# A change to a kernel

A Trainium2 kernel in Tile. Each change is traced through the code before it is run; then its result is given, and at the end why.

## The inputs

From the reference program:

~~~python
kernel_name = 'mk_gnn_preln_d4_gnn_r16_dd09b7'
~~~

The reference program's inputs, by name, type and shape:

~~~text
x: float32 [6250, 128]
src: int32 [106250]
dst: int32 [106250]
edge_type_500: int32 [106250]
L0_gnn_rel_emb: float32 [500, 128]
L0_gnn_W_neighbor: float32 [128, 128]
L0_gnn_loop_weight: float32 [128, 128]
L1_gnn_W_in: float32 [128, 256]
L1_gnn_b_in: float32 [256]
L1_gnn_router_W: float32 [3, 512, 8]
L1_gnn_router_b: float32 [3, 8]
L1_gnn_weak_W: float32 [3, 4, 256, 256]
L1_gnn_weak_b: float32 [3, 4, 256]
L1_gnn_strong_W1: float32 [3, 4, 256, 512]
L1_gnn_strong_b1: float32 [3, 4, 512]
L1_gnn_strong_W2: float32 [3, 4, 512, 256]
L1_gnn_strong_b2: float32 [3, 4, 256]
L1_gnn_conf_W: float32 [3, 256, 1]
L1_gnn_conf_b: float32 [3, 1]
L1_gnn_W_out: float32 [256, 128]
L1_gnn_b_out: float32 [128]
L2_gnn_W1: float32 [128, 128]
L2_gnn_b1: float32 [128]
L2_gnn_W2: float32 [128, 1]
L2_gnn_b2: float32 [1]
L2_gnn_W4: float32 [128, 128]
L2_gnn_b4: float32 [128]
L3_gnn_Wl: float32 [3, 128, 128]
L3_gnn_bl: float32 [3, 128]
L3_gnn_Wr: float32 [3, 128, 128]
~~~

## The kernel

This version passes the check below. Parts that the changes do not touch are left out, as marked.

~~~python
from contextlib import ExitStack
import concourse.bass as bass
import concourse.tile as tile
from concourse import mybir
from concourse.masks import make_identity
from concourse._compat import with_exitstack
F32 = mybir.dt.float32
BF16 = mybir.dt.bfloat16
F32R = mybir.dt.float32r
I32 = mybir.dt.int32
I16 = mybir.dt.int16
U8 = mybir.dt.uint8
# ... lines 13 to 19 left out
NP = NT * P
BW = 512
NBLK = 13
E = 106250
NCH = 832
# ... lines 25 to 30 left out
ATOT = NBLK * NP * BW
CTOT = NBLK * TYP * BW
# ... lines 33 to 38 left out
HALO = 48
# ... lines 40 to 43 left out
ABS = NP * BW + 8 * GE
TOPB = 11
# ... lines 46 to 54 left out
def windows_of(b):
    r = []
    for g in range(NWG):
        lo, hi = max(win(g), b * BW), min(win(g) + P, b * BW + blk_tiles(b) * P)
        if lo < hi:
            r.append((g, lo - b * BW, hi - b * BW, lo - win(g)))
# ... lines 61 to 65 left out
def regular_order(tc, i, pool, psum):
    nc = tc.nc
    row = pool.tile([P, NCH + HALO], I32, name="ck_row")
    nc.sync.dma_start(row, bass.AP(tensor=i["dst_ext"].tensor, offset=i["dst_ext"].offset + HALO,
# ... lines 70 to 79 left out
    nc.vector.tensor_tensor(t, row[:, 1:NCH + 1], row[:, :NCH], ALU.subtract)
    nc.vector.tensor_reduce(m[:, 0:1], t, AX.X, ALU.min)
    t = pool.tile([P, NCH], F32, name="ck_t2")
    nc.vector.tensor_tensor(t, row[:, HALO:], row[:, :NCH], ALU.subtract)
# ... lines 84 to 94 left out
    one = pool.tile([P, P], F32, name="ck_one")
    nc.vector.memset(one, 1.0)
    ps = psum.tile([P, 1], F32, name="ck_ps")
    nc.tensor.matmul(ps, one, bad, start=True, stop=True)
# ... lines 99 to 101 left out
def split3(nc, hi, mid, lo, x, pool, shape, tag):
    nc.scalar.copy(hi, x)
    r = pool.tile(shape, F32, name="split_r", tag=tag)
    nc.vector.tensor_tensor(r, x, hi, ALU.subtract)
    nc.scalar.copy(mid, r)
    nc.vector.tensor_tensor(lo, r, mid, ALU.subtract)
@with_exitstack
def regular_path(ctx: ExitStack, tc: tile.TileContext, i: dict, out: bass.AP):
    nc = tc.nc
    const = ctx.enter_context(tc.tile_pool(name="rconst", bufs=1))
    dram = ctx.enter_context(tc.tile_pool(name="rdram", bufs=1, space=bass.MemoryType.DRAM))
    small = ctx.enter_context(tc.tile_pool(name="rsmall", bufs=3))
    parts = [(0, TOPB), (TOPB, NBLK)]
    adjs = [dram.tile([(hi - lo) * ABS, 1], U8, name=f"adj2_{lo}") for lo, hi in parts]
    adj_v = [adjs[k][(b - lo) * ABS:(b - lo) * ABS + NP * BW].rearrange("(p t d) o -> p t (d o)", t=NT, p=P)
             for k, (lo, hi) in enumerate(parts) for b in range(lo, hi)]
    inv_d = dram.tile([2, NBLK * BW], F32, name="rinv_d")
# ... lines 119 to 160 left out
    with tc.tile_pool(name="gb", reuse_waits="tile", bufs=1) as gp:
        bias_rows(gbias, [(0, 1, slice(0, H), i["L1_gnn_b_in"][None, :]),
                          (1, 1, slice(0, D), i["L1_gnn_b_out"][None, :]),
                          (2, 1, slice(0, D), i["L2_gnn_b1"][None, :]),
                          (3, 1, slice(0, D), i["L2_gnn_b4"][None, :])], H, gp, "gb")
    deg_r = const.tile([P, NT], F32, name="rdeg_r")
    inv_r = const.tile([P, NT], F32, name="rinv_r")
    dloc = const.tile([P, NCH], F32, name="dloc")
    def layer_norm_relu(dst, src, pool):
        for c in range(7):
            sl = slice(7 * c, 7 * c + 7)
            s = small.tile([P, 7], F32, name="rln_s")
            nc.vector.tensor_reduce(s, src[:, sl, :], AX.X, ALU.add)
            nm = small.tile([P, 7], F32, name="rln_nm")
            nc.vector.tensor_scalar(nm, s, -1.0 / D, None, op0=ALU.mult)
            nc.vector.tensor_tensor(dst[:, sl, :], src[:, sl, :],
                                    nm[:, :, None].to_broadcast([P, 7, D]), ALU.add)
            sq = pool.tile([P, 7, D], F32, name="rln_sq", tag="ln_sq")
            nc.scalar.activation(sq, dst[:, sl, :], AF.Square)
            v = small.tile([P, 7], F32, name="rln_v")
            nc.vector.tensor_reduce(v, sq, AX.X, ALU.add)
            sd = small.tile([P, 7], F32, name="rln_sd")
            nc.scalar.activation(sd, v, AF.Sqrt, bias=eps_c, scale=1.0 / D)
            r = small.tile([P, 7], F32, name="rln_r")
            nc.vector.reciprocal(r, sd)
            nc.vector.scalar_tensor_tensor(dst[:, sl, :], dst[:, sl, :], 0.0,
                                           r[:, :, None].to_broadcast([P, 7, D]),
                                           op0=ALU.max, op1=ALU.mult)
    def rsqrt_clipped(dst, n2, n):
        c = small.tile([P, 4], F32, name="rrq_c")
        nc.vector.tensor_scalar(c[:, :n], n2, 1e-24, None, op0=ALU.max)
        s = small.tile([P, 4], F32, name="rrq_s")
        nc.scalar.activation(s[:, :n], c[:, :n], AF.Sqrt)
        nc.vector.reciprocal(dst, s[:, :n])
    def split_halves(hi, lo, x):
        nc.vector.tensor_copy(hi, x)
        nc.vector.tensor_tensor(lo, x, hi, ALU.subtract)
    def aggregate(b, pool, psum, rows2, ag, bufs, extra=()):
        w = blk_tiles(b) * P
        ps = psum.tile([P, BW], F32, tag="agg", name="ragg1")
        for g in range(0, NT, ag):
            n = min(ag, NT - g)
            a = pool.tile([P, ag, BW], U8, name="ra_in", tag="a_in", bufs=bufs)
            nc.sync.dma_start(a[:, :n], adj_v[b][:, g:g + n, :])
            ar = pool.tile([P, ag, BW], F32R, name="ra_r", tag="a_r", bufs=2 if ag > 4 else 3)
            m = (n * 4 + 6) // 7 if n > 4 else 2
            nc.vector.tensor_copy(ar[:, :min(m, n), :w], a[:, :min(m, n), :w])
            if n > m:
                nc.scalar.copy(ar[:, m:n, :w], a[:, m:n, :w])
            for k in range(n):
                for s in range(2):
                    nc.tensor.matmul(ps[:, :w], rows2[:, s, g + k, :], ar[:, k, :w], start=(g + k == 0 and s == 0),
                                     stop=(not extra and g + k == NT - 1 and s == 1))
        for k, (lhs, rhs) in enumerate(extra):
            for s in range(3):
                nc.tensor.matmul(ps[:, :w], lhs[:, s, :], rhs, start=False, stop=(k == len(extra) - 1 and s == 2))
        return ps, w
    def transposed(dst, rows, b, psum):
        nt = blk_tiles(b)
        p = psum.tile([P, 4, P], F32, tag="mm", name="rtr")
        for k in range(nt):
            nc.tensor.transpose(p[:, k, :], rows[:, 4 * b + k, :], ident)
        nc.scalar.copy(dst[:, :nt * P], p[:, :nt, :].rearrange("p t d -> p (t d)"))
    with ExitStack() as prep:
        def pool(name, bufs, **kw):
            return prep.enter_context(tc.tile_pool(name=name, reuse_waits="tile", bufs=bufs, **kw))
        big = pool("rbig0", 1)
        h = big.tile([P, NT, D], F32, name="rh0")
        nc.vector.memset(h[:, NT - 1, :], 0.0)
        nc.sync.dma_start(h[:, :NT - 1, :], rows_of(i["x"], 0, NT - 1))
        nc.sync.dma_start(h[:N - (NT - 1) * P, NT - 1, :], i["x"][(NT - 1) * P:N, :])
        pp = pool("rprep", 1)
        p2 = pool("rprep2", 2)
        zn = NT * BW // 4
        zero = pp.tile([P, zn // 4], F32, name="rzero")
# ... lines 236 to 243 stand in the diff
        with tc.tile_pool(name="rcols", reuse_waits="tile", bufs=1) as cp:
            dst_c = cp.tile([P, NWG, WG], I32, name="rdst_c")
            nc.sync.dma_start(dst_c.rearrange("p g k -> p (g k)"), i["dst_cols"])
            typ_c = cp.tile([P, NCH], I32, name="rtyp_c")
            nc.sync.dma_start(typ_c, i["typ_cols"])
            base = cp.tile([P, NWG, WG], I32, name="rbase")
            nc.gpsimd.iota(base, pattern=[[241, NWG], [0, WG]], base=0, channel_multiplier=0)
            nc.vector.tensor_scalar(base, base, 3, None, op0=ALU.logical_shift_right)
            nc.vector.tensor_scalar(base, base, -49.0, 0.0, op0=ALU.add, op1=ALU.max)
            nc.vector.tensor_scalar(base, base, float(NP - P), None, op0=ALU.min)
            nc.vector.tensor_tensor(dloc.rearrange("p (g k) -> p g k", k=WG), dst_c, base, ALU.subtract)
            nc.vector.tensor_copy(typ_f, typ_c)
        rel3 = pp.tile([P, TYT, 3, D], BF16, name="rel3")
        with tc.tile_pool(name="rrel", reuse_waits="tile", bufs=1) as rp:
            rel = rp.tile([P, TYT, D], F32, name="rrel")
            nc.vector.memset(rel[:, TYT - 1, :], 0.0)
            nc.sync.dma_start(rel[:, :TYT - 1, :], rows_of(i["L0_gnn_rel_emb"], 0, TYT - 1))
# ... lines 261 to 267 stand in the diff
        nc.sync.dma_start(wn, i["L0_gnn_W_neighbor"])
        wl = pp.tile([P, D], F32, name="rwl0")
        nc.sync.dma_start(wl, i["L0_gnn_loop_weight"])
        lp = pool("rl0", 2)
        ps_c = pool("ps_c", 1, space=bass.MemoryType.PSUM)
        ps_a = pool("ps_a0", 2, space=bass.MemoryType.PSUM)
        ps_m = pool("ps_m0", 2, space=bass.MemoryType.PSUM)
        iota_t = pp.tile([P, TYP], I16, name="iota_t")
        nc.gpsimd.iota(iota_t, pattern=[[1, TYP]], base=0, channel_multiplier=0)
        trash = pp.tile([P, 8 * GJ], I32, name="rtrash")
        nc.gpsimd.iota(trash, pattern=[[P, 8 * GJ]], base=0, channel_multiplier=1)
        wpg = GE // (WG * P)
        span = [(win(wpg * g) // BW, (win(wpg * g + wpg - 1) + P - 1) // BW) for g in range(NG)]
        ixs = pp.tile([P, 2, NG, GJ], I32, name="ixs")
        cnt = pp.tile([P, NG, GJ], U8, name="rcnt")
        QG = 4
        quarter = {}
        def keys_of(q):
            w = []
            for nm in ("src", "dst"):
                t = p2.tile([P, QG, GW], I32, name=f"w_{nm}")
                e = i[f"{nm}_ext"]
                nc.scalar.dma_start(t, bass.AP(tensor=e.tensor, offset=e.offset + q * QG * GE,
                                             ap=[[GJ, P], [GE, QG], [1, GW]]))
                w.append(t)
            ws, wd = w
            low = p2.tile([P, QG, GW], I32, name="w_low")
            nc.vector.tensor_scalar(low, wd, BW - 1, None, op0=ALU.bitwise_and)
            key = p2.tile([P, QG, GW], F32, name="w_key")
            nc.vector.scalar_tensor_tensor(key, low, 8192.0, ws, op0=ALU.mult, op1=ALU.add)
            own = slice(HALO, HALO + GJ)
            t1 = p2.tile([P, QG, GJ], I32, name="w_t1")
            nc.vector.tensor_scalar(t1, wd[:, :, own], 9, None, op0=ALU.logical_shift_right)
            t2 = p2.tile([P, QG, GJ], I32, name="w_t2")
            nc.vector.tensor_scalar(t2, ws[:, :, own], P - 1, None, op0=ALU.bitwise_and)
            t4 = p2.tile([P, QG, GJ], I32, name="w_t4")
            nc.vector.tensor_scalar(t4, ws[:, :, own], 7, None, op0=ALU.logical_shift_right)
            t5 = p2.tile([P, QG, GJ], I32, name="w_t5")
            nc.vector.scalar_tensor_tensor(t5, t2, float(NT), t4, op0=ALU.mult, op1=ALU.add)
            quarter[q] = (key, t1, t5, low)
        def places(s):
            q, r = divmod(s, QG)
            if q not in quarter:
                keys_of(q)
            key, blk, row, low = quarter[q]
            k = key[:, r, :]
            around = bass.AP(tensor=k.tensor, offset=k.offset, ap=[k.ap[0], [1, GJ], [1, 2 * HALO + 1]])
            eq = p2.tile([P, GJ, 2 * HALO + 1], BF16, name="req")
            nc.vector.tensor_tensor(eq, around, key[:, r, HALO:HALO + GJ][:, :, None].to_broadcast(
                [P, GJ, 2 * HALO + 1]), ALU.is_equal)
            v = p2.tile([P, GJ], F32, name="rv")
            nc.vector.tensor_reduce(v, eq[:, :, :HALO], AX.X, ALU.add)
            n = p2.tile([P, GJ], F32, name="rn")
            nc.vector.tensor_reduce(n, eq[:, :, HALO:], AX.X, ALU.add)
            nc.vector.tensor_copy(cnt[:, s, :], n)
            lo, hi = span[s]
            for k, (b0, b1) in enumerate(parts):
                if hi < b0 or lo >= b1:
                    continue
                end = min(hi + 1, b1) - b0
                m = p2.tile([P, GJ], I32, name="rfirst")
                if lo < b0 or hi >= b1:
                    f = p2.tile([P, GJ], F32, name="rinpart")
                    nc.vector.tensor_scalar(f, blk[:, r, :], float(TOPB), 1.0,
                                            op0=ALU.is_lt if k else ALU.is_ge, op1=ALU.mult)
                    nc.vector.tensor_tensor(f, f, v, ALU.add)
                    nc.vector.tensor_scalar(m, f, 0.5, -1.0, op0=ALU.is_lt, op1=ALU.mult)
                else:
                    nc.vector.tensor_scalar(m, v, 0.5, -1.0, op0=ALU.is_lt, op1=ALU.mult)
                rel = p2.tile([P, GJ], I32, name="rrel_b")
                nc.vector.tensor_scalar(rel, blk[:, r, :], float(b0), float(ABS // BW),
                                        op0=ALU.subtract, op1=ALU.mult)
                nc.vector.tensor_tensor(rel, rel, row[:, r, :], ALU.add)
                ix = p2.tile([P, GJ], I32, name="rix")
                nc.vector.scalar_tensor_tensor(ix, rel, 9, low[:, r, HALO:HALO + GJ],
                                               op0=ALU.logical_shift_left, op1=ALU.bitwise_or)
                tr = p2.tile([P, GJ], I32, name="rtr")
                nc.vector.tensor_scalar(tr, trash[:, s % 8 * GJ:(s % 8 + 1) * GJ], (end - 1) * ABS + NP * BW, None,
                                        op0=ALU.bitwise_or)
                nc.vector.tensor_tensor(ix, ix, tr, ALU.bitwise_xor)
                nc.vector.tensor_tensor(ix, ix, m, ALU.bitwise_and)
                nc.vector.tensor_tensor(ixs[:, k, s, :], ix, tr, ALU.bitwise_xor)
        def scatter(s):
            lo, hi = span[s]
            for k, (b0, b1) in enumerate(parts):
                if hi < b0 or lo >= b1:
                    continue
                end = min(hi + 1, b1) - b0
                for j in range(GJ):
                    d = nc.gpsimd.indirect_dma_start(
                        out=adjs[k][0:end * ABS],
                        out_offset=bass.IndirectOffsetOnAxis(ap=ixs[:, k, s, j:j + 1], axis=0),
# ... lines 360 to 365 stand in the diff
            nonlocal scattered
            while scattered >= reach[b][0]:
                scatter(scattered)
                scattered -= 1
        h2r = pp.tile([P, 2, NT, D], F32R, name="h02")
        with tc.high_priority():
            for g in reversed(range(NG)):
                places(g)
        prepare(NBLK - 1)
        layer_norm_relu(h, h, p2)
        for g in range(0, NT, 7):
            split_halves(h2r[:, 0, g:g + 7], h2r[:, 1, g:g + 7], h[:, g:g + 7])
        def mm_tile(shape, name):
            return ps_m.tile(shape, F32, tag="mm", name=name)
        for b in reversed(range(NBLK)):
            nt = blk_tiles(b)
            ts = slice(4 * b, 4 * b + nt)
            w = nt * P
            prepare(max(b - 1, 0))
            xb = lp.tile([P, 4, D], F32, name="rxb0")
            full = min(nt, NT - 1 - 4 * b)
            if full < nt:
                nc.vector.memset(xb[:, full], 0.0)
                nc.scalar.dma_start(xb[:N - (NT - 1) * P, full], i["x"][(NT - 1) * P:N, :])
            if full:
                nc.scalar.dma_start(xb[:, :full], rows_of(i["x"], 4 * b, full))
            ct = ps_c.tile([P, TYT, BW], F32, name="ct")
            wins = windows_of(b)
            for n, (g, lo, hi, off) in enumerate(wins):
                oht = lp.tile([P, WG, TYP], BF16, name="oht")
                ohd = lp.tile([P, WG, P], BF16, name="ohd")
                for k in range(WG):
                    c = g * WG + k
                    nc.vector.tensor_scalar(oht[:, k, :], iota_t, typ_f[:, c:c + 1], None, op0=ALU.is_equal)
                    nc.vector.tensor_scalar(ohd[:, k, :], iota_b, dloc[:, c:c + 1], None, op0=ALU.is_equal)
                    for q in range(TYT):
                        nc.tensor.matmul(ct[:, q, lo:hi], oht[:, k, q * P:(q + 1) * P],
                                         ohd[:, k, off:off + hi - lo], start=(n == 0 and k == 0),
                                         stop=(n == len(wins) - 1 and k == WG - 1), skip_group_check=True)
            ty = lp.tile([P, TYT, BW], BF16, name="rty")
            for q in range(TYT):
                (nc.scalar.copy if q % 2 else nc.vector.tensor_copy)(ty[:, q, :w], ct[:, q, :w])
            p_dg = mm_tile([P, BW], "rdg")
            for k in range(TYT):
                nc.tensor.matmul(p_dg[:, :w], ones_b, ty[:, k, :w], start=(k == 0), stop=(k == TYT - 1))
            dg = lp.tile([P, BW], F32, name="rdgs", bufs=1)
            nc.vector.tensor_scalar(dg[:, :w], p_dg[:, :w], 1.0, None, op0=ALU.max)
            iv = lp.tile([P, BW], F32, name="riv", bufs=1)
            nc.vector.reciprocal(iv[:, :w], dg[:, :w])
            nc.scalar.dma_start(inv_d[0:1, b * BW:b * BW + w], iv[0:1, :w])
            ind = lp.tile([P, BW], F32, name="rind", bufs=1)
            nc.vector.tensor_scalar(ind[:, :w], p_dg[:, :w], 1.0, None, op0=ALU.min)
            nc.scalar.dma_start(inv_d[1:2, b * BW:b * BW + w], ind[0:1, :w])
            p_dr = mm_tile([P, 4], "rdr")
            for t in range(nt):
                for k in range(TYT):
                    nc.tensor.matmul(p_dr[:, t:t + 1], ty[:, k, t * P:(t + 1) * P], ones_b[:, 0:1],
                                     start=(k == 0), stop=(k == TYT - 1))
            nc.vector.tensor_copy(deg_r[:, ts], p_dr[:, :nt])
            dm = small.tile([P, 4], F32, name="rdm")
            nc.vector.tensor_scalar(dm[:, :nt], p_dr[:, :nt], 1.0, None, op0=ALU.max)
            nc.vector.reciprocal(inv_r[:, ts], dm[:, :nt])
            dsq = small.tile([P, 4], F32, name="rdsq")
            nc.scalar.activation(dsq[:, :nt], dm[:, :nt], AF.Sqrt)
# ... lines 430 to 435 stand in the diff
                                  zero[:, :n * XW])
                tc.keep_in_program_order(d)
            ag = lp.tile([P, BW], F32, name="rag")
            nc.vector.tensor_copy(ag[:, :w], ps[:, :w])
            hT = lp.tile([P, BW], F32, name="rhT0")
            transposed(hT, h, b, ps_m)
            pn = mm_tile([P, 4, D], "rpn")
            pl = mm_tile([P, 4, D], "rpl")
            for t in range(nt):
                nc.tensor.matmul(pn[:, t, :], ag[:, t * P:(t + 1) * P], wn, start=True, stop=True)
                nc.tensor.matmul(pl[:, t, :], hT[:, t * P:(t + 1) * P], wl, start=True, stop=True)
            r = lp.tile([P, 4, D], F32, name="rr0", bufs=1)
            nc.vector.tensor_tensor(r[:, :nt, :], pn[:, :nt, :],
                                    dis[:, :nt][:, :, None].to_broadcast([P, nt, D]), ALU.mult)
            nc.vector.tensor_tensor(r[:, :nt, :], r[:, :nt, :], pl[:, :nt, :], ALU.add)
            nc.vector.scalar_tensor_tensor(xb[:, :nt], r[:, :nt, :], 0.0, xb[:, :nt],
                                           op0=ALU.max, op1=ALU.add)
            nc.scalar.dma_start(rows_of(x_d[0], 4 * b, nt), xb[:, :nt])
    l1 = ExitStack()
    wp = l1.enter_context(tc.tile_pool(name="rl1w", reuse_waits="tile", bufs=1))
    w_in = wp.tile([P, H], F32, name="rw_in")
    nc.sync.dma_start(w_in, i["L1_gnn_W_in"])
    w_out = wp.tile([P, 2, D], F32, name="rw_out")
    nc.sync.dma_start(w_out, rows_of(i["L1_gnn_W_out"], 0, 2))
    b_in = wp.tile([P, 2], F32, name="rb_in")
    nc.sync.dma_start(b_in, i["b_in_cols"])
    tri = wp.tile([P, P], BF16, name="tri")
    nc.vector.tensor_scalar(tri, iota_f, iota_p, None, op0=ALU.is_gt)
    ecap = wp.tile([P, 8, 8], F32, name="ecap")
    nc.gpsimd.iota(ecap, pattern=[[0, 8], [NP, 8]], base=0, channel_multiplier=0,
                   allow_small_or_imprecise_dtypes=True)
    token = wp.tile([P, NT], F32, name="token")
    nc.gpsimd.iota(token, pattern=[[P, NT]], base=0, channel_multiplier=1,
                   allow_small_or_imprecise_dtypes=True)
    spot = wp.tile([P, 4], F32, name="spot")
    nc.gpsimd.iota(spot, pattern=[[P, 4]], base=0, channel_multiplier=1,
                   allow_small_or_imprecise_dtypes=True)
    def first_step(l, r2, h1, ap, ps_a, ps_m, rt, bias, total):
        def mm_tile(shape, name):
            return ps_m.tile(shape, F32, tag="mm", name=name)
        nh = 2 if l else 1
        def inputs(b):
            nt = blk_tiles(b)
            w = nt * P
            hT = ap.tile([P, 2, BW], F32, name="rhT1", bufs=2)
            if l == 0:
                old = ap.tile([P, 4, H], F32, name="rold", tag="old", bufs=2)
                xT = ap.tile([P, BW], F32, name="rxT")
                transposed(xT, h1, b, ps_m)
                for f in range(2):
                    pb = mm_tile([P, BW], "rpb")
                    nc.tensor.matmul(pb[:, :w], w_in[:, f * P:(f + 1) * P], xT[:, :w], start=True, stop=True)
                    nc.scalar.activation(hT[:, f, :w], pb[:, :w], AF.Identity, bias=b_in[:, f:f + 1])
                for t in range(nt):
                    pr = mm_tile([P, H], "rpr")
                    nc.tensor.matmul(pr, xT[:, t * P:(t + 1) * P], w_in, start=True, stop=False)
                    nc.tensor.matmul(pr, sel(0), gbias, start=False, stop=True)
                    nc.scalar.copy(old[:, t, :], pr)
                nc.sync.dma_start(rows_of(hf_d, 4 * b, nt), old[:, :nt])
            else:
                old = olds[b]
                for f in range(2):
                    p = mm_tile([P, 4, P], "rtr1")
                    for t in range(nt):
                        nc.tensor.transpose(p[:, t, :], old[:, t, f * P:(f + 1) * P], ident)
                    nc.scalar.copy(hT[:, f, :w], p[:, :nt, :].rearrange("p t d -> p (t d)"))
            return hT
        def aggregated(b, ps, iv):
            nt = blk_tiles(b)
            w = nt * P
            ag = ap.tile([P, 2, BW], F32, name="rag1", tag="ag", bufs=2)
            if l:
                nc.vector.tensor_tensor(ag[:, :, :w], ps[:, :, :w], iv[:, None, :w].to_broadcast([P, 2, w]), ALU.mult)
                return ag
            izf = ap.tile([P, BW], F32, name="izf")
            nc.sync.dma_start(izf[:, :w], bcast_rows(inv_d, NBLK * BW + b * BW, w))
# ... lines 512 to 521 left out
        def rest(b, hT, ag):
# ... lines 523 to 547 left out
            for k in range(2):
# ... lines 549 to 556 left out
                lo = small.tile([P, 4], F32, name=f"rlo{k}")
                nc.vector.tensor_reduce(lo[:, :nt], c[:, :nt], AX.X, ALU.min)
                m = mask[:, :nt, k, :]
                nc.vector.tensor_tensor(m, c[:, :nt], lo[:, :nt][:, :, None].to_broadcast([P, nt, 8]),
# ... lines 561 to 583 left out
            nc.tensor.matmul(pk[:, :n, :], tri, mj[:, :n, :], start=True, stop=False)
            nc.tensor.matmul(pk[:, :n, :], ones_b, ahead[:, :n, :], start=False, stop=True)
            yield
            for k in range(2):
                nc.vector.tensor_tensor(xs[k][:, :nt, H], sgo[:, k, :nt], sgo[:, 2, :nt], ALU.mult)
                nc.vector.tensor_copy(xs[k][:, :nt, H + 1], token[:, 4 * b:4 * b + nt])
            pl = small.tile([P, 8, 8], F32, name="rplace")
            nc.vector.tensor_tensor(pl[:, :n], pk[:, :n, :], ecap[:, :n], ALU.add)
            nc.vector.tensor_tensor(pl[:, :n], pl[:, :n], mj[:, :n, :], ALU.mult)
            plf = small.tile([P, 8], F32, name="rplf")
            nc.vector.tensor_reduce(plf[:, :n], pl[:, :n], AX.X, ALU.add)
            pli = small.tile([P, 8], I32, name="rpli")
            nc.vector.tensor_copy(pli[:, :n], plf[:, :n])
            for t in range(nt):
                for k in range(2):
                    d = nc.gpsimd.indirect_dma_start(
                        out=list_d[:], out_offset=bass.IndirectOffsetOnAxis(ap=pli[:, 2 * t + k:2 * t + k + 1], axis=0),
                        in_=xs[k][:, t, :], in_offset=None)
                    tc.declare_no_dep(d.ins, group=f"list{l}", reason="places are distinct")
                    tc.add_to_no_dep_group(f"list{l}", d.ins)
            yield
        olds = {}
        loads = [(b, g) for b in range(NBLK) for g in range(0, NT, AG1)]
        tiles = []
        def load(n):
            if n < len(loads):
                b, g = loads[n]
                c = min(AG1, NT - g)
                a = ap.tile([P, AG1, BW], U8, name="ra_in", tag="a_in", bufs=4)
                nc.sync.dma_start(a[:, :c], adj_v[b][:, g:g + c, :])
                tiles.append(a)
        def rows(k):
            nt = blk_tiles(k)
            ts = slice(4 * k, 4 * k + nt)
            res = ap.tile([P, 4, XW], F32, name="rres", tag=f"x{k % 2}", bufs=2)
            (nc.scalar if k % 2 else nc.sync).dma_start(res[:, :nt, :H], rows_of(hf_d, 4 * k, nt))
            nc.scalar.copy(r2[:, 0, ts, :], res[:, :nt, :H])
            nc.vector.tensor_tensor(r2[:, 1, ts, :], res[:, :nt, :H], r2[:, 0, ts, :], ALU.subtract)
        for n in range(3):
            load(n)
        pending = None
        for b in range(NBLK):
            nt = blk_tiles(b)
            w = nt * P
            if l:
                olds[b] = ap.tile([P, 4, H], F32, name="rold", tag="old", bufs=2)
                nc.scalar.dma_start(olds[b][:, :nt], rows_of(hf_d, 4 * b, nt))
            iv = ap.tile([P, BW], F32, name="riv1", bufs=2)
            nc.sync.dma_start(iv[:, :w], bcast_rows(inv_d, b * BW, w))
            ps = ps_a.tile([P, nh, BW], F32, tag="agg", name=f"ragg{nh}")
            hT = None
            for n, g in enumerate(range(0, NT, AG1)):
                c = min(AG1, NT - g)
                if l and b == 0:
                    rows(n)
                load(len(tiles))
                a = tiles[b * ((NT + AG1 - 1) // AG1) + n]
                ar = ap.tile([P, AG1, BW], F32R, name="ra_r", tag="a_r", bufs=3)
                m = 2 + n % 2 if c == AG1 else c
                nc.vector.tensor_copy(ar[:, :m, :w], a[:, :m, :w])
                if m < c:
                    nc.scalar.copy(ar[:, m:c, :w], a[:, m:c, :w])
                for k in range(c):
                    for h_ in range(nh):
                        for s in range(2):
                            nc.tensor.matmul(ps[:, h_, :w], r2[:, s, g + k, h_ * P:(h_ + 1) * P], ar[:, k, :w],
                                             start=(g + k == 0 and s == 0), stop=(g + k == NT - 1 and s == 1))
                if n == 1:
                    hT = inputs(b)
                elif n > 2 and pending is not None:
                    next(pending, None)
            for _ in pending or ():
                pass
            pending = rest(b, hT, aggregated(b, ps, iv))
        for _ in pending:
            pass
        return total
    def second_step(l, count, cnt_f, bp, ps_t, ps_1, ps_2, b1, bias, weights):
        slots = [(bp.tile([P, 4, XW], F32, name=f"row{k}"), bp.tile([P, 2, BW], F32, name=f"at{k}")) for k in range(5)]
        def rows_t(e, g):
            n = min(4, NT - 4 * g)
            row, at = slots[e % 2 if g == 0 else 2 + g % 3]
            nc.sync.dma_start(row[:, :n], rows_of(list_d, e * NT + 4 * g, n))
            for f in range(2):
                p = ps_t.tile([P, 4, P], F32, name="rtr3")
                for t in range(n):
                    nc.tensor.transpose(p[:, t, :], row[:, t, f * P:(f + 1) * P], ident)
                (nc.scalar.copy if f else nc.vector.tensor_copy)(
                    at[:, f, :n * P], p[:, :n, :].rearrange("p t d -> p (t d)"))
            return row, at
        def group(e, g, row, at):
            n = min(4, NT - 4 * g)
            w = n * P
            off = small.tile([P, 4], F32, name="roff")
            nc.vector.tensor_scalar(off, spot, cnt_f[:, e:e + 1], float(-4 * P * g), op0=ALU.subtract, op1=ALU.is_ge)
            to = bp.tile([P, 4], I32, name="rto", bufs=3)
            nc.vector.scalar_tensor_tensor(off, spot, float(NP), off, op0=ALU.add, op1=ALU.mult)
            nc.vector.tensor_tensor(to[:, :n], off[:, :n], row[:, :n, H + 1], ALU.max)
            y = bp.tile([P, 4, H], F32, name="ry", bufs=3)
            nxt = None
            if e >= NE:
                st1, st2 = weights[e]
                sh = []
                for f in range(4):
                    p1 = ps_1.tile([P, BW], F32, name="rp1")
                    for k in range(2):
                        nc.tensor.matmul(p1[:, :w], st1[:, k, f * P:(f + 1) * P], at[:, k, :w],
                                         start=(k == 0), stop=(k == 1))
                    s = bp.tile([P, BW], F32, name="rsh", bufs=5)
                    nc.scalar.activation(s[:, :w], p1[:, :w], AF.Relu, bias=b1[:, e - NE, f:f + 1])
                    sh.append(s)
                if 4 * (g + 1) < NT:
                    nxt = rows_t(e, g + 1)
                for t in range(n):
                    p2_ = ps_2.tile([P, H], F32, name="rp2")
                    for f in range(4):
                        nc.tensor.matmul(p2_, sh[f][:, t * P:(t + 1) * P], st2[:, f, :], start=(f == 0), stop=False)
                    nc.tensor.matmul(p2_, sel(e // 2), bias[:, (e % 2) * H:(e % 2 + 1) * H], start=False, stop=True)
                    nc.vector.tensor_scalar(y[:, t, :], p2_, row[:, t, H:H + 1], None, op0=ALU.mult)
            else:
                wk = weights[e]
                for t in range(n):
                    p2_ = ps_2.tile([P, H], F32, name="rp2")
                    for k in range(2):
                        nc.tensor.matmul(p2_, at[:, k, t * P:(t + 1) * P], wk[:, k, :], start=(k == 0), stop=False)
                    nc.tensor.matmul(p2_, sel(e // 2), bias[:, (e % 2) * H:(e % 2 + 1) * H], start=False, stop=True)
                    nc.scalar.activation(y[:, t, :], p2_, AF.Relu, scale=row[:, t, H:H + 1])
                if 4 * (g + 1) < NT:
                    nxt = rows_t(e, g + 1)
            for t in range(n):
                d = nc.gpsimd.indirect_dma_start(
                    out=hf_d[:], out_offset=bass.IndirectOffsetOnAxis(ap=to[:, t:t + 1], axis=0),
                    in_=y[:, t, :], in_offset=None, compute_op=ALU.add)
                tc.declare_no_dep(d.ins, group=f"y{l}{e}", reason="places are distinct")
                tc.add_to_no_dep_group(f"y{l}{e}", d.ins)
            return nxt
        def cascade(e, g, row, at):
            with tc.If(count[e] > 4 * P * g):
# ... lines 722 to 728 stand in the diff
            cascade(e, 0, *first)
            first = ahead
    for l in range(NL):
        rt = wp.tile([P, 4, 9], F32, name="rrt", bufs=2)
        nc.vector.memset(rt, 0.0)
        nc.sync.dma_start(rt[:, :, 0:8], rows_of(i["L1_gnn_router_W"][l], 0, 4))
        nc.sync.dma_start(rt[:, 0:2, 8:9], rows_of(i["L1_gnn_conf_W"][l], 0, 2))
        b1 = wp.tile([P, NE, 4], F32, name="rb1", bufs=2)
        nc.sync.dma_start(b1, i["strong_b1_cols"][l].rearrange("p (e f) -> p e f", e=NE))
        bias = wp.tile([P, BW], BF16, name="rbias", bufs=2)
        bias_rows(bias, [
            (0, 2, slice(0, BW), i["L1_gnn_weak_b"][l].rearrange("(a e) f -> a (e f)", a=2)),
            (2, 2, slice(0, BW), i["L1_gnn_strong_b2"][l].rearrange("(a e) f -> a (e f)", a=2)),
            (4, 1, slice(0, 8), i["L1_gnn_router_b"][l:l + 1, :]),
            (4, 1, slice(8, 9), i["L1_gnn_conf_b"][l:l + 1, :])], BW, wp, "bs")
        with tc.tile_pool(name=f"rl1r{l}", reuse_waits="tile", bufs=1) as rp, tc.tile_pool(name=f"rl1a{l}", reuse_waits="tile", bufs=1) as ap, \
                tc.tile_pool(name=f"ps_a1{l}", reuse_waits="tile", bufs=2, space=bass.MemoryType.PSUM) as ps_a, \
                tc.tile_pool(name=f"ps_m1{l}", reuse_waits="tile", bufs=4, space=bass.MemoryType.PSUM) as ps_m:
            h1 = None
            r2 = rp.tile([P, 2, NT, H if l else D], F32R, name=f"r2{l}")
            if l == 0:
                h1 = rp.tile([P, NT, D], F32, name="rh1")
                for g in range(0, NT, 7):
                    nc.sync.dma_start(h1[:, g:g + 7], rows_of(x_d[0], g, 7))
                layer_norm_relu(h1, h1, ap)
                for g in range(0, NT, 7):
                    split_halves(r2[:, 0, g:g + 7], r2[:, 1, g:g + 7], h1[:, g:g + 7])
            total = wp.tile([P, 8], BF16, name="rtotal0", bufs=2)
            nc.vector.memset(total, 0.0)
            total = first_step(l, r2, h1, ap, ps_a, ps_m, rt, bias, total)
            pc = ps_m.tile([P, 8], F32, tag="mm", name="rpc")
            nc.tensor.matmul(pc, ones_b, total, start=True, stop=True)
            cnt_f = wp.tile([P, 8], F32, name="cnt_f", bufs=2)
            nc.vector.tensor_copy(cnt_f, pc)
            cnt_i = wp.tile([P, 8], I32, name="cnt_i", bufs=2)
            nc.vector.tensor_copy(cnt_i, pc)
        _, count = nc.values_load_multi_w_load_instructions(
            cnt_i[0:1, :], skip_runtime_bounds_check_because="lengths of lists of at most NP rows")
        with tc.tile_pool(name=f"rl1b{l}", reuse_waits="tile", bufs=1) as bp, \
                tc.tile_pool(name=f"ps_t{l}", reuse_waits="tile", bufs=2, space=bass.MemoryType.PSUM) as ps_t, \
                tc.tile_pool(name=f"ps_1{l}", reuse_waits="tile", bufs=3, space=bass.MemoryType.PSUM) as ps_1, \
                tc.tile_pool(name=f"ps_2{l}", reuse_waits="tile", bufs=3, space=bass.MemoryType.PSUM) as ps_2:
            weights = {}
            for e in range(NE):
                st1 = bp.tile([P, 2, 2 * H], F32, name=f"st1_{e}")
                nc.scalar.dma_start(st1, rows_of(i["L1_gnn_strong_W1"][l, e], 0, 2))
                st2 = bp.tile([P, 4, H], F32, name=f"st2_{e}")
                nc.scalar.dma_start(st2, rows_of(i["L1_gnn_strong_W2"][l, e], 0, 4))
                weights[NE + e] = st1, st2
            for e in range(NE):
                wk = bp.tile([P, 2, H], F32, name=f"wk_{e}")
                nc.scalar.dma_start(wk, rows_of(i["L1_gnn_weak_W"][l, e], 0, 2))
                weights[e] = wk
            second_step(l, count, cnt_f, bp, ps_t, ps_1, ps_2, b1, bias, weights)
    with tc.tile_pool(name="rl1c", reuse_waits="tile", bufs=2) as lp, \
            tc.tile_pool(name="ps_m1c", reuse_waits="tile", bufs=4, space=bass.MemoryType.PSUM) as ps_m:
        for b in range(NBLK):
            nt = blk_tiles(b)
            w = nt * P
            res = lp.tile([P, 4, H], F32, name="rres", bufs=4)
            nc.sync.dma_start(res[:, :nt], rows_of(hf_d, 4 * b, nt))
            oT = lp.tile([P, 2, BW], F32, name="roT")
            for f in range(2):
                p = ps_m.tile([P, 4, P], F32, tag="mm", name="rtr4")
                for t in range(nt):
                    nc.tensor.transpose(p[:, t, :], res[:, t, f * P:(f + 1) * P], ident)
                nc.scalar.copy(oT[:, f, :w], p[:, :nt, :].rearrange("p t d -> p (t d)"))
            xb = lp.tile([P, 4, D], F32, name="rxb")
            nc.scalar.dma_start(xb[:, :nt, :], rows_of(x_d[0], 4 * b, nt))
            po = ps_m.tile([P, 4, D], F32, tag="mm", name="rpo")
            for t in range(nt):
                for f in range(2):
                    nc.tensor.matmul(po[:, t, :], oT[:, f, t * P:(t + 1) * P], w_out[:, f, :],
                                     start=(f == 0), stop=False)
                nc.tensor.matmul(po[:, t, :], sel(1), gbias[:, :D], start=False, stop=True)
# ... lines 804 to 811 left out
    with tc.tile_pool(name="rl2", reuse_waits="tile", bufs=1) as cp:
# ... lines 813 to 824 left out
        with tc.tile_pool(name="rl2n", reuse_waits="tile", bufs=2) as lp, \
                tc.tile_pool(name="ps_m2", reuse_waits="tile", bufs=8, space=bass.MemoryType.PSUM) as ps_m:
            layer_norm_relu(h2, x, lp)
            for b in range(NBLK):
# ... lines 829 to 856 left out
        with tc.tile_pool(name="rl2e", reuse_waits="tile", bufs=3) as ep, \
# ... lines 858 to 860 left out
            spans = [windows_of(b) for b in range(NBLK)]
            for g in range(NWG):
# ... lines 863 to 891 left out
                for b in range(NBLK):
# ... lines 893 to 895 left out
                    _, lo, hi, off = mine[0]
# ... lines 897 to 900 left out
                    for k in range(WG):
                        rhs = ohw[:, k, off:off + hi - lo]
                        nc.tensor.matmul(am[:, lo:hi], ss[:, k, 0:D], rhs, start=(first and k == 0),
                                         stop=(last and k == WG - 1), skip_group_check=True)
                        nc.tensor.matmul(aw[:, lo:hi], ones, rhs, start=(first and k == 0),
# ... lines 906 to 919 left out
    with tc.tile_pool(name="rl3", reuse_waits="tile", bufs=2) as lp, \
# ... lines 921 to 936 left out
        for l in range(NL):
# ... lines 938 to 941 left out
            for b in range(NBLK):
# ... lines 943 to 1006 left out
def general_path(ctx: ExitStack, tc: tile.TileContext, i: dict, out: bass.AP):
    nc = tc.nc
    const = ctx.enter_context(tc.tile_pool(name="const", bufs=1))
    dram = ctx.enter_context(tc.tile_pool(name="dram", bufs=1, space=bass.MemoryType.DRAM))
# ... lines 1011 to 1016 left out
    adj = dram.tile([ATOT + P, 1], F32, name="adj")
    typ = dram.tile([CTOT + P, 1], F32, name="typ")
    inv_d = dram.tile([2, NBLK * BW], F32, name="inv_d")
# ... lines 1020 to 1024 left out
    adj_v = adj[0:ATOT].rearrange("(b t p d) o -> b t p (d o)", b=NBLK, t=NT, p=P)
    typ_v = typ[0:CTOT].rearrange("(b t p d) o -> b t p (d o)", b=NBLK, t=TYT, p=P)
# ... lines 1027 to 1075 left out
    def aggregate(b, pool, rows, nh, extra=()):
# ... lines 1077 to 1079 left out
        for g in range(0, NT, AG):
            n = min(AG, NT - g)
            a = pool.tile([P, AG, BW], F32, name="a_in", tag="a_in", bufs=3)
            nc.sync.dma_start(a[:, :n, :w], adj_v[b, g:g + n, :, :w].rearrange("t p d -> p t d"))
# ... lines 1084 to 1101 left out
    with tc.tile_pool(name="prep", bufs=1) as pp, tc.tile_pool(name="prep2", bufs=2) as p2:
        zn = NBLK * BW // 2
        zero = pp.tile([P, zn], F32, name="zero")
        nc.gpsimd.memset(zero, 0.0)
        typ_z = typ[0:CTOT].rearrange("(n p f) o -> n p (f o)", p=P, f=zn)
        for k in range(CTOT // (P * zn)):
            nc.sync.dma_start(typ_z[k], zero)
        nc.sync.dma_start(typ[CTOT:].rearrange("(p f) o -> p (f o)", p=P), zero[:, :1])
        nc.sync.dma_start(adj[ATOT:].rearrange("(p f) o -> p (f o)", p=P), zero[:, :1])
        adj_z = adj[0:ATOT].rearrange("(n p f) o -> n p (f o)", p=P, f=zn)
        for k in range(ATOT // (P * zn)):
            (nc.sync if k % 2 else nc.scalar).dma_start(adj_z[k], zero)
        az = (NT + 1) * (D + 1) // 2
        for a in acc_d:
            for k in range(2):
                nc.sync.dma_start(a.rearrange("(k p f) d -> k p (f d)", k=2, p=P)[k], zero[:, :az])
# ... lines 1118 to 1149 left out
        for b in range(NCH // CB):
# ... lines 1151 to 1175 left out
            for c in range(CB):
                for mat, (ix, v) in zip((adj, typ), found):
# ... lines 1178 to 1181 left out
    with tc.tile_pool(name="l0", bufs=2) as lp:
# ... lines 1183 to 1191 left out
        for b in range(NBLK):
# ... lines 1193 to 1241 left out
    with tc.tile_pool(name="l1w", bufs=1) as wp, tc.tile_pool(name="l1", bufs=1) as lp:
# ... lines 1243 to 1249 left out
        for l in range(NL):
# ... lines 1251 to 1276 left out
            for b in range(NBLK):
# ... lines 1278 to 1332 left out
                for k in range(2):
# ... lines 1334 to 1341 left out
                    lo = small.tile([P, 4], F32, name=f"lo{k}")
                    nc.vector.tensor_reduce(lo[:, :nt], c[:, :nt], AX.X, ALU.min)
                    m = small.tile([P, 4, 8], F32, name=f"m{k}")
                    nc.vector.tensor_tensor(m[:, :nt], c[:, :nt],
                                            lo[:, :nt][:, :, None].to_broadcast([P, nt, 8]), ALU.is_equal)
# ... lines 1347 to 1430 left out
    with tc.tile_pool(name="l2", bufs=1) as cp:
# ... lines 1432 to 1445 left out
        with tc.tile_pool(name="l2n", bufs=2) as lp:
            layer_norm_relu(h2, x, lp)
            for b in range(NBLK):
# ... lines 1449 to 1527 left out
    with tc.tile_pool(name="l3", bufs=2) as lp:
# ... lines 1529 to 1535 left out
        for l in range(NL):
# ... lines 1537 to 1541 left out
            for b in range(NBLK):
# ... lines 1543 to 1625 left out
~~~

## The check

Each version is built for the chip and then run in the instruction-level simulator with its race detector on. The run must end, and the outputs must be finite and agree with the reference within bounds. A version can fail by a data race, a semaphore race, a deadlock, NaN or inf, wrong values, a read of memory that it has not written, or a refusal by the build. The simulator fills memory that was never written with NaN and refuses most reads of bytes that still belong to an earlier tile. Tile gives a tile its slot at its first write; tiles of one tag take their slots in the order in which the code first writes them, while other ready work may be reordered; a deadlock over slots is found when the kernel is built. The race detector takes semaphore waits and drains, with what follows from them, as order. Queue order serves between TensorE's matmuls and transposes, except in the row-tile case below; on another engine it does not order a compute instruction's write after an earlier compute instruction's read, whatever the distance. It also counts as data races, when nothing orders them, two engines on one PSUM bank and 32-partition quadrant, reads included; two matmuls from different row tiles of one tiling mode into one bank and quadrant; and two Pool instructions in which different Q7 cores both read or both write the same 16 partitions, the cores being counted from each operand's start partition. A wait on an engine's compute instruction covers its earlier compute instructions. Most reads of SBUF or PSUM bytes last written under another tensor's name are refused, padding included.

## Change 1, to the kernel above

~~~diff
--- before.py
+++ after.py
@@ -236,8 +236,13 @@
         nc.vector.memset(zero, 0.0)
         def clear(b):
             for k in range(4):
-                nc.sync.dma_start(adj_v[b].rearrange("p t d -> p (t d)")[:, k * zn:(k + 1) * zn],
-                                  zero.bitcast(U8))
+                d = nc.sync.dma_start(adj_v[b].rearrange("p t d -> p (t d)")[:, k * zn:(k + 1) * zn],
+                                      zero.bitcast(U8))
+                tc.add_to_no_dep_group(f"clear{b}", d.ins)
+                if b < NBLK - 5:
+                    tc.keep_in_program_order(d)
+                    tc.declare_no_dep(d.ins, group=f"adj{int(b >= TOPB)}",
+                                      reason="edges before reach later blocks alone")
         for b in (NBLK - 1, NBLK - 2):
             clear(b)
         typ_f = pp.tile([P, NCH], F32, name="typ_f")
@@ -261,7 +266,7 @@
             nc.sync.dma_start(rel[:NTY - (TYT - 1) * P, TYT - 1, :],
                                 i["L0_gnn_rel_emb"][(TYT - 1) * P:NTY, :])
             split3(nc, rel3[:, :, 0, :], rel3[:, :, 1, :], rel3[:, :, 2, :], rel, rp, [P, TYT, D], "relr")
-        for b in reversed(range(NBLK - 2)):
+        for b in reversed(range(NBLK - 5, NBLK - 2)):
             clear(b)
         nc.sync.dma_start(rows_of(hf_d, NT, 4), zero[:, :4 * H].rearrange("p (t f) -> p t f", f=H))
         wn = pp.tile([P, D], F32, name="rwn")
@@ -360,6 +365,9 @@
                         in_=cnt[:, s, j:j + 1], in_offset=None)
                     tc.declare_no_dep(d.ins, group=f"adj{k}", reason="places are distinct, blocks complete")
                     tc.add_to_no_dep_group(f"adj{k}", d.ins)
+                    for c in range(NBLK):
+                        if not lo <= c <= hi:
+                            tc.declare_no_dep(d.ins, group=f"clear{c}", reason="no edge of the group reaches the block")
         reach = [[g for g in range(NG) if span[g][0] <= b <= span[g][1]] for b in range(NBLK)]
         scattered = NG - 1
         def prepare(b):
@@ -430,6 +438,8 @@
             dis = small.tile([P, 4], F32, name="rdis")
             nc.vector.reciprocal(dis[:, :nt], dsq[:, :nt])
             ps, _ = aggregate(b, lp, ps_a, h2r, AG1, 3, [(rel3[:, k], ty[:, k, :w]) for k in range(TYT)])
+            if b >= 5:
+                clear(b - 5)
             for r in range(6 * (8 - b), 8 * NT, 6 * 9) if b <= 8 else ():
                 n = min(6, 8 * NT - r)
                 d = nc.sync.dma_start(list_d.rearrange("(p r) f -> p r f", p=P)[:, r:r + n, :].rearrange("p r f -> p (r f)"),
@@ -722,7 +732,7 @@
                 nxt = group(e, g, row, at)
                 if nxt:
                     cascade(e, g + 1, *nxt)
-        order = [4, 5, 6, 7, 0, 1, 2, 3]
+        order = [4, 0, 5, 1, 6, 2, 7, 3]
         first = rows_t(order[0], 0)
         for n, e in enumerate(order):
             ahead = rows_t(order[n + 1], 0) if n + 1 < len(order) else None
~~~

### Trace

1. The diff, hunk by hunk.
 - `clear(b)`: each of the four zeroing DMAs joins group `clear{b}`. For `b < 8` each is also kept in program order and declared free of dependence on `adj{int(b >= TOPB)}`.
 - The preparation loop now clears only blocks 10, 9 and 8, where it used to clear 10 down to 0.
 - `scatter(s)`: each indirect DMA is declared free of `clear{c}` for every block c outside `lo..hi`.
 - The block loop calls `clear(b - 5)` after `aggregate(b, ...)` when `b >= 5`.
 - `second_step`: `order` becomes `[4, 0, 5, 1, 6, 2, 7, 3]`. It touches the hand-made `slots` (tiles `row0..4`, `at0..4`), the `list_d` reads and the `hf_d` accumulations.

2. Is every block still cleared, and early enough? Blocks 12 and 11 are cleared first, then 10, 9 and 8. Trip b=12 clears 7, b=8 clears 3, and b=5 clears 0. That makes 13 blocks, each cleared once. `prepare(max(b - 1, 0))` scatters every group that touches block b-1 or later. A group's lowest block depends on its width, and GE and WG stand in left-out lines. The iota pattern `[[241, NWG], ...]` shifted right by 3 gives a window step of about 30 nodes. If a group covers no more than a block's width, it reaches at most two blocks, so trip b needs block b-2. That block was cleared in trip b+3, or before the loop. Trip 12 needs 10 and trip 5 needs 3 (cleared in trip 8), which leaves a margin of three trips.

3. Can a late clear erase edges that were already scattered? At trip b the scattered groups reach down to about b-2, while the clear hits b-5. The trash places lie at `(end - 1) * ABS + NP * BW` and above, past the `NP * BW` bytes that `adj_v[b]` covers. No live byte is hit, so the declared independence matches the data.

4. Is the order "clear, then scatter" kept where it is needed? A scatter declares independence only under `if not lo <= c <= hi`, so it keeps its dependence on the clears of its own blocks. The clear's declaration names `adj0`, and its stated reason speaks of edges before it. Whether the declaration also binds members that join the group later is builder behaviour, and the printed lines do not show it. The existing scatter pattern declares first and joins afterwards, which suits a one-way reading. No fault is drawn from it.

5. Is the clear's source alive in the loop? `zero` is in `pp`, open until `prep` ends, and the `list_d` zeroing in the same loop already reads it. Its `zn // 4` F32 values are `zn` bytes, with zn = NT·128. With NT = 49, as the sevenfold slices suggest, that is 6272 bytes, so four pieces make 25088 = NT·BW. The operands are the same as before, and `keep_in_program_order(d)` is already called on a `sync` DMA in that loop. Of data, the clear waits only for `zero` (set long before) and not for a scatter, so it likely adds no cycle.

6. Do the aggregate reads still wait? `a` is loaded from `adj_v[b]`. The load carries no declaration, so it depends on overlapping clears and scatters alike. The loads in `first_step` are the same.

7. Now `order`. The slots are five fixed pairs, made once: `slots = [(bp.tile(... name=f"row{k}"), bp.tile(... name=f"at{k}")) for k in range(5)]`. The choice is `slots[e % 2 if g == 0 else 2 + g % 3]`. So group 0 of expert e always takes slot e % 2. The loop fetches one expert ahead: `ahead = rows_t(order[n + 1], 0)` runs before `cascade(e, 0, *first)`.

8. Does lookahead by parity still alternate? In the old order 4,5,6,7,0,1,2,3 the slots were 0,1,0,1,0,1,0,1, so neighbours never shared. In the new order 4,0,5,1,6,2,7,3 the slots are 0,0,1,1,0,0,1,1.
 - Before the loop: `rows_t(4, 0)` loads 512 rows of expert 4's list into `row0` and their transposes into `at0`.
 - n=0, e=4: `ahead = rows_t(0, 0)` loads expert 0's rows into the same `row0` and `at0`. Then `cascade(4, 0, row0, at0)` reads expert 0's rows.
 - n=1, e=0: `rows_t(5, 0)` goes to slot 1, and expert 0 reads slot 0 correctly.
 - n=2, e=5: `rows_t(1, 0)` overwrites slot 1, and expert 5 gets expert 1's rows.
 - n=4 and n=6 do the same to experts 6 and 7. n=7 has no lookahead, and expert 3 is right.

9. Could Tile rescue it by giving a fresh slot? No. `row0` is one tile object, not a new `tile()` call per expert. Tile keeps the traced order of write, overwrite and read, so the read correctly waits for the second write and gets the wrong data. No deadlock or unwritten memory follows.

10. What reaches the output? Inside `group(4, 0, ...)`, `at` feeds the strong weights, `row[:, t, H:H + 1]` is the gate and `row[:, :n, H + 1]` the destination token. All three belong to expert 0. Up to 512 entries of each strong list are never processed, and other tokens receive strong-expert sums that they should not. This holds in every layer and goes through `hf_d` into the final output. All the numbers stay finite.

11. A side effect: the DMAs in group `y{l}{e}` are declared distinct. With group 0 taken from another list, a token could occur both there and in a later group of expert 4, or zero rows could repeat token 0. Two unordered accumulates could then meet on one `hf_d` row. The Trainium skill warns that accumulates on the same bytes lose additions unless the earlier DMA's semaphore is waited for. Whether this happens depends on the routing.

12. Weighing: the clear/scatter reordering appears sound on the printed lines. The slot collision is certain on every schedule and corrupts all four strong experts. The race of step 11 needs particular data. The forecast is finite but wrong values, with a data race as the lesser possibility.

Verdict before the run: it gives wrong values (chance of passing: 3 in 100).

### Result

The version failed with a data race.

~~~text
RaceCondition: Single-core race (core 0)
READ(hf_d_116) without proper synchronization with prior op WRITE(hf_d_116) that updates DMASW2_49 to 4464, but this READ only waited on DMASW2_49 >= 4448. Both are SDMA packets (numbered per (queue, engine) ring, over the whole run, in the order their producers registered them): prior is packet #1042 on SWDGE queue 0 (qPoolDynamic) engine 9; current is packet #1046 on SWDGE queue 0 (qPoolDynamic) engine 5: different SDMA engines of one queue, and nothing but a waited semaphore orders packets across engines. Remedy: wait the earlier DMA's semaphore before issuing the later one, or keep every p [cut]
Prior Instruction I-20327 :  PL DMACopy wait:S[DVE_49]>=4116 out=[dt.float32@hf_d_116_set:[[256, 6784], [1, 256]]] in=[dt.float32@ry_20263_set:[[1024, 128], [1, 256]], dt.int32@rto_20260_set:[[4, 128], [1, 1]], R[Pool_last_index_20325]] queue=qPoolDynamic mode=Copy oob_is_err=True cce_op=AluOpType.add single_packet=False ant_dge_precooked=False  update:S[DMASW2_49]+=16
Current Instruction I-20407 :  PL DMACopy wait:S[DVE_49]>=4124 out=[dt.float32@hf_d_116_set:[[256, 6784], [1, 256]]] in=[dt.float32@ry_20343_set:[[1024, 128], [1, 256]], dt.int32@rto_20340_set:[[4, 128], [1, 1]], R[Pool_last_index_20405]] queue=qPoolDynamic mode=Copy oob_is_err=True cce_op=AluOpType.add single_packet=False ant_dge_precooked=False  update:S[DMASW6_49]+=16
~~~

## Trying a fix

Steps 8 and 11 found this: I-20327 and I-20407 accumulate on hf_d from ry_20263 and ry_20343, likely one expert's groups; DMASW2_49 reaches 4464, but only 4448 was awaited. The repair must alternate first-group slots by position in `order`, restoring distinct tokens and correct rows.

~~~diff
--- before.py
+++ after.py
@@ -673,5 +673,5 @@
         def rows_t(e, g):
             n = min(4, NT - 4 * g)
-            row, at = slots[e % 2 if g == 0 else 2 + g % 3]
+            row, at = slots[order.index(e) % 2 if g == 0 else 2 + g % 3]
             nc.sync.dma_start(row[:, :n], rows_of(list_d, e * NT + 4 * g, n))
             for f in range(2):
~~~

Positions 0 to 7 give slots 0,1,0,1,0,1,0,1, so no lookahead overwrites rows still to be read, and one expert's accumulations name distinct tokens again. `order` is assigned before the first call of `rows_t`. No tile or instruction is added. What remains is that the interrupted run never checked the outputs, so a fault of values in the moved clears could still show; the race-free run of the preparation speaks against it. Chance of passing: 90 in 100.

The patched version passed the check.

The run confirms that the check passes with slots chosen by `order.index(e) % 2`; the patched version was not run on a chip. The patch cures the fault, adds no wait and gives up no part of the change. The loop over `enumerate(order)` could instead hand `rows_t` the parity of the position that it fetches, which is `n + 1` for the lookahead. The moved clears passed together with the new order, and no run tested them alone.

## Why change 1 failed

Accumulates within one group `y{l}{e}` have no wait for each other's bytes of `hf_d`, because `tc.declare_no_dep(d.ins, group=f"y{l}{e}", reason="places are distinct")` dropped it. That is safe only while their places differ; the rule comes from the code and the message. The two reported accumulates belong to one expert, because those of different experts are in different groups and keep their dependence. Before the change, one list supplied all groups of an expert. After it, group 0 of each strong expert holds rows of a weak expert's list, while the later groups hold its own, so one token can stand in both. A chip would be harmed: the Trainium skill says an accumulate beside another on the same bytes can be lost, and the rows are wrong anyway.

The trace in hindsight. Steps 7 to 10 found the slot collision, and step 11 found the reported race. Step 12 went wrong: it ranked "finite but wrong values" first because the collision is certain, and called the race "the lesser possibility".

It did not weigh that a race, where the data allow one, is reported first. Values are compared after the run has ended, while the race detector speaks during it.

Step 11 left the overlap at "depends on the routing" and did not estimate it. The code has `for k in range(2)` place each token in two lists, and each of the four strong experts takes in up to 512 rows of another list. One token shared with a nearby later group of the same expert can suffice; from three groups on, the reuse of the three `ry` slots makes the later accumulate wait. The `count[e] > 4 * P * g` test still has to admit that later group.

Wrong values from the mixed rows remain expected, since the failing run ended before a comparison. The patched version has neither fault, since both come from the shared slot. The clear and scatter changes of steps 2 to 6 stand in it.

To carry over. When a processing order changes, recompute any buffer choice keyed on the item's number, such as `e % 2` with one item of lookahead. If the mixed-up rows feed accumulates whose dependence was declared away because places are distinct, and places can now coincide, expect the race report before the value comparison.
